# A change to a kernel

A Trainium2 kernel in raw Bass. Each change is traced through the code before it is run; then its result is given, and at the end why.

## The inputs

From the reference program:

~~~python
kernel_name = 'mk_seq_postln_d1_jaxref_r4_98ecc4'
~~~

The reference program's inputs, by name, type and shape:

~~~text
L0_attn_hidden: float32 [8, 512, 512]
L0_attn_time_decay: float32 [512]
L0_attn_time_first: float32 [512]
L0_attn_time_mix_key: float32 [1, 1, 512]
L0_attn_time_mix_value: float32 [1, 1, 512]
L0_attn_time_mix_receptance: float32 [1, 1, 512]
L0_attn_Wk: float32 [512, 512]
L0_attn_Wv: float32 [512, 512]
L0_attn_Wr: float32 [512, 512]
L0_attn_Wo: float32 [512, 512]
L0_ffn_router_w: float32 [8, 512]
L0_ffn_down_w: float32 [8, 16, 512]
L0_ffn_up_w: float32 [8, 512, 16]
~~~

## The kernel

This version passes the check below. Parts that the changes do not touch are left out, as marked.

~~~python
import math
from contextlib import ExitStack
import concourse.bass as bass
from concourse import mybir
F32 = mybir.dt.float32
F32R = mybir.dt.float32r
ALU = mybir.AluOpType
ACT = mybir.ActivationFunctionType
AX = mybir.AxisListType
NB, T, H = 8, 512, 512
C = H // 128
NT = T // 128
# ... lines 13 to 15 left out
U = NB * C
LAST = NB - 1
# ... lines 18 to 24 left out
def rwkv_moe_postln(nc, x, xt, vec, wk, wv, wr, wo, dr, up, tri, out):
    with ExitStack() as ctx:
# ... lines 27 to 46 left out
        KH, KL = sb("KH", [128, C, T], F32R), sb("KL", [128, C, T], F32R)
        VH, VL = sb("VH", [128, C, T], F32R), sb("VL", [128, C, T], F32R)
        RH, RL = sb("RH", [128, C, T], F32R), sb("RL", [128, C, T], F32R)
# ... lines 50 to 54 left out
        JUNK = sb("JUNK", [128, T])
# ... lines 56 to 71 left out
        PK = [bank("PK0"), bank("PK1")]
        PV, PR = bank("PV"), bank("PR")
        PP, PH, PT, PU = bank("PP"), bank("PH"), bank("PT"), bank("PU")
# ... lines 75 to 77 left out
        def full(b, which, c):
            if b == 0:
                flat = [h[:, :, :].rearrange("p n h -> p (n h)")[:, 0:T] for h in (DR, *HS)]
                return ((RW[:, 2, :], flat[0], JUNK[:, :], KT[:, NKT - 1, :]), [RW[:, 3 + i, :] for i in range(C)],
# ... lines 82 to 91 left out
            return slice(i, i + 1)
        STEPS = [(b, 0, NT) for b in range(LAST)] + [(LAST, 0, NT // 2), (LAST, NT // 2, NT)]
        spare = EX[:, :, :].rearrange("p a t -> p (a t)")
        def step_of(t):
            b, n = divmod(t, NT)
            return b + (b == LAST and n >= NT // 2)
        class Part:
            def __init__(self, k):
                self.b, lo, hi = STEPS[k]
                self.tiles, self.n = range(NT * self.b + lo, NT * self.b + hi), hi - lo
                tail = self.b == LAST
                hs = spare[:, 0:NT * HD].rearrange("p (n h) -> p n h", n=NT) if tail else HS[self.b % 2]
                gs = spare[:, 640:736].rearrange("p (i e) -> p i e", i=3) if tail else GS
                gm = spare[:, 768:780].rearrange("p (i n) -> p i n", i=3) if tail else GM
                own = KT[:, 2:4, :] if k == LAST - 1 else X1T
                s1, s2, pairs = (M, DEN, NUM) if tail else (own[:, 0, :], own[:, 1, :], own[:, 1, :])
                self.s1, self.s2 = (a[:, EI * lo:EI * hi] for a in (s1, s2))
                self.gt, self.eq = (pairs[:, o + E * E * lo:o + E * E * hi] for o in (0, 256))
                self.hs = hs[:, lo:hi, :]
# ... lines 111 to 117 stand in the diff
        def tail_bank(t, *banks):
            return banks[t % NT][:, :]
        def projected_at(t):
            if t // NT == LAST:
                return tail_bank(t, PP, PT, PK[0], PH)
            return (PU if t // NT == LAST - 1 and t % 2 else PP)[:, :]
        def turned_at(t):
            return tail_bank(t, PK[1], PV, PK[1], PV) if t // NT == LAST else PT[:, :]
        def x1t_at(t):
            b, n = divmod(t, NT)
            if b == LAST:
                return D[:, :, 128 * n:128 * n + 128]
            if b == 0:
                return AGT[:, :].rearrange("p (c t) -> p c t", c=C)
            return X1T[:, 2 + t % 2, :].rearrange("p (c t) -> p c t", c=C)
        def hidden_at(t):
            return ((PR, PP)[t % 2] if t // NT == LAST else PH)[:, 0:HD]
        def up_at(t):
            if t // NT == LAST:
# ... lines 137 to 143 stand in the diff
        def normalised(t):
            return t + 1 - sum(m <= t for m in FINISHED)
        def squared(t, measured):
            return t + 1 - sum(m <= t for m in measured)
        def hs_at(t):
            p = PARTS[step_of(t)]
            return p.hs[:, t - p.tiles[0], :]
        FIRST, SPLIT = NT, NT * LAST
        ODD = 3 * C
        def by_pool(n):
            return n - (n >= ODD)
        def rw_at(u):
            b, c = divmod(u, C)
            return 2 * (C - 1) - c if b % 2 else c
        def half_at(b, c):
            return C - 1 - c if b % 2 else c
        def first_mix(which, c):
            return c + 1 + C * which if which == 2 else c + 1 + 2 * which + 2 * (c >= 2)
        def halved(t):
# ... lines 163 to 165 left out
        q = sems("vec ws00 ws01 ws02 ws10 ws11 ws12 ws20 ws21 ws22 wo dr up tri out0 out1 out2 out3 xt0 xt1 xt2 xt3 xn0 xn1 xn2 xn3 xm0 xm1 xm2 xm3 "
                 "rh rl7 woh wol wol1 th tl cm idn etd td cc hw lwk lwv lwr z0 om y "
                 "d kt hi lo k v r kc vc rc m w rl eb ea eq den p num bb c e rr t g ln f rw "
                 "wo_ res st1 mv1 sq1 lv1 rs1 nm1 nrp tr x1t h hc gx gm gd gr gs gw gt ge gq ga gk gg "
                 "sa se sl sg sh agd agt agc up_ res2 st2 mv2 sq2 lv2 rs2 nrm2 fin fina upx upm upc uph upl upt utc agl rl1")
# ... lines 171 to 178 left out
        def batch(b):
            return 0 <= b < NB
# ... lines 181 to 185 left out
        def _(eng):
# ... lines 187 to 190 left out
            def load_xn(b, n):
                if b == LAST:
                    eng.wait_ge(q["kt"], 3 * C * NB)
# ... lines 194 to 205 left out
            def load_w(dst, src, s, lo=0, hi=H):
                eng.dma_start(dst[:, :, lo:hi], src.rearrange("(c p) n -> p c n", p=128)[:, :, lo:hi])\
# ... lines 208 to 214 left out
            for i, (lo, hi) in enumerate(((0, 128), (128, 256), (256, H))):
                if i:
                    load_w(X1T, wk, f"ws0{i}", lo, hi)
                load_w(XN[0], wv, f"ws1{i}", lo, hi)
                load_w(XN[1], wr, f"ws2{i}", lo, hi)
# ... lines 220 to 237 left out
            for b in range(1, LAST):
                if b == LAST - 1:
                    eng.wait_ge(q["lo"], by_pool(3 * C * (LAST - 1) + C + 2))
# ... lines 241 to 257 left out
            for n in range(NT):
                eng.wait_ge(q[f"out{n}"], 16 * NB)
        @block.tensor
        def _(eng):
# ... lines 262 to 269 left out
            def split(dst, weights, high, low, u, which, freed):
# ... lines 271 to 277 left out
                for c in range(C):
                    if first:
                        eng.wait_ge(q["hi"], C * (3 * (b - 1) + which) + c + 1)
# ... lines 281 to 284 left out
                    elif first:
                        eng.wait_ge(q["lo"], by_pool(C * (3 * (b - 1) + which) + c + 1))
# ... lines 287 to 290 left out
            def key(u):
                if u >= 2:
                    eng.wait_ge(q["num"], u - 1)
                last = split(PK[u % 2], (WKH, WKL), KH, KL, u, 0, "kc") if u >= C else whole(PK[u % 2], X1T, u, 0)
# ... lines 295 to 311 left out
            def project(t):
# ... lines 313 to 315 left out
                else:
                    eng.wait_ge(q["res"], t - (b == LAST - 1 and n > 0))
                if b == LAST - 1 and n == 1:
                    eng.wait_ge(q["res2"], NT * (LAST - 2))
# ... lines 320 to 336 left out
            def project_high(t):
                n = t % NT
                if n == 0:
                    eng.wait_ge(q["res"], NT * LAST)
                elif n == 1:
                    eng.wait_ge(q["x1t"], NT * LAST)
                elif n == 2:
# ... lines 344 to 356 left out
            def turn(t):
                b, n = divmod(t, NT)
                if t == 0:
                    eng.wait_ge(q["idn"], 1)
                elif b < LAST:
                    eng.wait_ge(q["x1t"], t)
                elif n == 0:
                    eng.wait_ge(q["num"], U)
                elif n == 1:
                    eng.wait_ge(q["c"], U)
                else:
                    eng.wait_ge(q["x1t"], t - 1)
                eng.wait_ge(q["nrp"], t + 1)
                for c in range(C):
                    last = eng.transpose(turned_at(t)[:, 128 * c:128 * c + 128],
                                         xn_at(t)[:, 128 * c:128 * c + 128], IDN[:, :])
                last.then_inc(q["tr"], 1)
            def hidden(t):
                b, n = divmod(t, NT)
                if t == 0:
                    eng.wait_ge(q["dr"], 16)
# ... lines 378 to 384 stand in the diff
                    eng.wait_ge(q["hc"], t)
                eng.wait_ge(q["x1t"], t + 1)
                for c in range(C):
                    last = eng.matmul(hidden_at(t), x1t_at(t)[:, c, :], DR[:, c, :],
                                      start=(c == 0), stop=(c == C - 1))
                last.then_inc(q["h"], 1)
            def ffn_turn(k):
# ... lines 392 to 402 stand in the diff
                    eng.wait_ge(q["res2"], NT * k)
                for n in range(p.n):
                    o = slice(128 * n, 128 * n + 128)
                    last = eng.transpose(p.turned_at[:, o], p.s2[:, o], IDN[:, :])
                last.then_inc(q["agt"], 1)
            def ffn_up(t):
                b, n = divmod(t, NT)
                k = step_of(t)
                o = 128 * (t - PARTS[k].tiles[0])
                if t == 0:
                    eng.wait_ge(q["uph"], 1)
                    eng.wait_ge(q["upl"], 1)
# ... lines 415 to 430 stand in the diff
                    eng.wait_ge(q["res2"], t)
                if k < LAST - 1:
                    eng.matmul(up_at(t), AGH[:, o:o + 128], UPH[:, :], start=True, stop=False)
                    eng.matmul(up_at(t), AGH[:, o:o + 128], UPL[:, :], start=False, stop=False)
                    last = eng.matmul(up_at(t), AGL[:, o:o + 128], UPH[:, :], start=False, stop=True)
                else:
                    eng.wait_ge(q["utc"], 1)
                    last = eng.matmul(up_at(t), PARTS[k].agt[:, o:o + 128], UPT, start=True, stop=True)
                last.then_inc(q["up_"], 1)
            eng.wait_ge(q["z0"], 1)
            for n in (T, T, T, T // 2):
                eng.matmul(PP[:, 0:n], RW[:, 0, 0:128], RW[:, 0, 0:n], start=True, stop=True)
            key(0)
            value(0)
            key(1)
            for s in SLOTS:
                b, j = divmod(s, C)
                t2, t3 = NT * (b - 2), NT * (b - 3)
                now, past = tiles_of(s), tiles_of(s - 1)
# ... lines 450 to 456 left out
                if j == 0 and batch(b - 3):
                    ffn_up(t3 + 3)
# ... lines 459 to 461 left out
                if j == 3 and s < U - 1 and batch(b - 2):
                    ffn_up(t2 + 1)
                if j == 2 and s < U - 2 and batch(b - 2):
                    ffn_turn(b - 2)
# ... lines 466 to 471 left out
                if j == 3 and s < U - 1 and batch(b - 2):
                    ffn_up(t2 + 2)
                if s < U - 1:
                    value(s + 1)
                for t in past[:1]:
                    hidden(t)
                for t in past[1:] if s < U - 1 else []:
                    turn(t)
                for t in now[1:]:
                    project(t)
                for t in past[1:] if s == U - 3 else []:
                    hidden(t)
                if s == U - 2:
                    ffn_turn(b - 2)
                if j == 2 and s < U - 2 and batch(b - 2):
                    ffn_up(t2)
            t5, t6, t7 = (NT * (LAST - i) for i in (2, 1, 0))
            hidden(t6 + 3)
            for t in range(t7, t7 + 3):
                project_high(t)
            for t in range(t7, t7 + 3):
# ... lines 493 to 514 stand in the diff
            ffn_up(t6 + 2)
            ffn_turn(LAST + 1)
            ffn_up(t6 + 3)
            for t in range(t7, NT * NB):
                ffn_up(t)
        @block.scalar
        def _(eng):
            eng.preload_act_table_set(TABLES)
            def act(s, *a, **k):
                eng.activation(*a, **k).then_inc(q[s], 1)
            def decay_gates(u):
                j, w, ex = u % C, PK[u % 2], EX
                eng.wait_ge(q["w"], u + 1)
                if u:
                    eng.wait_ge(q["num"], u)
                    eng.wait_ge(q["bb"], u)
                    eng.wait_ge(q["e"], u)
                if u == 0:
                    eng.wait_ge(q["cc"], 2)
                act("rl", ex[:, 0, :], w[:, :], ACT.Relu, scale=-1.0)
                act("rl", ex[:, 1, :], w[:, :], ACT.Relu, bias=QB[:, j:j + 1], scale=-1.0)
                act("rl", w[:, :], w[:, :], ACT.Relu)
            def decay_exps(u):
                w, ex = PK[u % 2], EX
# ... lines 539 to 554 left out
            def highs(b, which, chunks=range(C)):
                high, done, freed = ((KH, "k", "kc"), (VH, "v", "vc"), (RH, "r", "rc"))[which]
                for c in chunks:
                    eng.wait_ge(q["kt"], C * (3 * b + which) + c + 1)
                    if b > 1 and c < C - 1:
                        eng.wait_ge(q[freed], (C - 1) * (b - 2) + c + 1)
                    elif b > 1:
                        eng.wait_ge(q[done], C * b)
                    act("hi", high[:, c, :], full(b, which, c), ACT.Copy)
            def spread(t):
                if t in MEASURED1:
                    i = MEASURED1.index(t)
                    eng.wait_ge(q["mv1"], i + 1)
                    act("lv1", LV1[:, col(t)], MV[:, 5 + i, 1:2], ACT.Ln, bias=EPS)
                else:
                    eng.wait_ge(q["res"], t + 1)
                    act("sq1", JUNK[:, :], xn_at(t), ACT.Square, bias=SUM1[:, col(t)], scale=-float(H),
                        accum_out=SQ1[:, col(t)])
                    eng.wait_ge(q["sq1"], squared(t, MEASURED1))
                    act("lv1", LV1[:, col(t)], SQ1[:, col(t)], ACT.Ln, bias=EPS, scale=float(H) ** -3)
                eng.wait_ge(q["lv1"], t + 1)
                act("rs1", RS1[:, col(t)], LV1[:, col(t)], ACT.Exp, scale=-0.5)
            def spread2(t, n=1):
                cols = slice(col(t).start, col(t).start + n)
                if t in MEASURED:
                    i = MEASURED.index(t)
                    eng.wait_ge(q["mv2"], i + n)
                    eng.activation(LV2[:, cols], MV[:, i:i + n, 1], ACT.Ln, bias=EPS).then_inc(q["lv2"], n)
                else:
                    for u in range(t, t + n):
                        eng.wait_ge(q["res2"], u + 1)
                        act("sq2", JUNK[:, :] if u == t else KT[:, 0, :], xn_at(u), ACT.Square, accum_out=SQ2[:, col(u)])
                    eng.wait_ge(q["sq2"], squared(t + n - 1, MEASURED))
                    eng.activation(LV2[:, cols], SQ2[:, cols], ACT.Ln, bias=EPS, scale=1.0 / H).then_inc(q["lv2"], n)
                eng.wait_ge(q["lv2"], t + n)
                eng.activation(RS2[:, cols], LV2[:, cols], ACT.Exp, scale=-0.5).then_inc(q["rs2"], n)
            def square2(t, junk):
                eng.wait_ge(q["res2"], t + 1)
                act("sq2", junk, xn_at(t), ACT.Square, accum_out=SQ2[:, col(t)])
            def root2(t, n):
                cols = slice(col(t).start, col(t).start + n)
                eng.wait_ge(q["sq2"], squared(t + n - 1, MEASURED))
                eng.activation(LV2[:, cols], SQ2[:, cols], ACT.Ln, bias=EPS, scale=1.0 / H).then_inc(q["lv2"], n)
                eng.wait_ge(q["lv2"], t + n)
                eng.activation(RS2[:, cols], LV2[:, cols], ACT.Exp, scale=-0.5).then_inc(q["rs2"], n)
            def turned(t):
                eng.wait_ge(q["tr"], t + 1)
                if t == NT * LAST:
                    eng.wait_ge(q["lo"], by_pool(3 * C * LAST))
                elif t == FIRST:
                    eng.wait_ge(q["wol"], 1)
                    eng.wait_ge(q["wol1"], 1)
                elif t and t < FIRST:
                    eng.wait_ge(q["h"], t)
                elif FIRST + 2 <= t < NT * LAST:
                    eng.wait_ge(q["h"], t - 1)
                act("x1t", x1t_at(t), turned_at(t).rearrange("p (c t) -> p c t", c=C), ACT.Copy)
# ... lines 612 to 622 left out
            def hidden_copy(t):
                eng.wait_ge(q["h"], t + 1)
                act("hc", hs_at(t), hidden_at(t), ACT.Copy)
            def ffn_in(k):
                p = PARTS[k]
                eng.wait_ge(q["hc"], p.tiles[-1] + 1)
                eng.wait_ge(q["agd"], min(k, LAST))
                if k < LAST - 1:
                    eng.wait_ge(q["up_"], NT * k)
                elif k == LAST - 1:
                    eng.wait_ge(q["lo"], by_pool(3 * C * LAST))
                act("sa", p.tiled(p.s1), p.hs[:, :, 0:EI], ACT.Relu, bias=CLIP)
                eng.wait_ge(q["gd"], k + 1)
                act("gx", p.gs[0], p.gs[0], ACT.Exp)
                eng.wait_ge(q["sa"], k + 1)
                act("se", p.s1, p.s1, ACT.Exp, scale=-1.0)
                eng.wait_ge(q["se"], k + 1)
                act("sl", p.s1, p.s1, ACT.Ln, bias=1.0, scale=math.exp(CLIP))
                eng.wait_ge(q["sl"], k + 1)
                act("sg", p.s1, p.s1, ACT.Exp, scale=-1.0)
            def ffn_out(k):
                p = PARTS[k]
                eng.wait_ge(q["agt"], k + 1)
                if k < LAST - 1:
                    eng.wait_ge(q["up_"], NT * k)
                elif k == LAST - 1:
                    eng.wait_ge(q["rw"], U)
                act("agc", p.agt, p.turned_at, ACT.Copy)
# ... lines 651 to 677 left out
            for s in SLOTS:
# ... lines 679 to 684 left out
                for t in past[1:]:
                    spread(t)
                if j == 0 and batch(b - 3):
                    spread2(t3 + 2)
                if j == 3 and s < U - 1 and batch(b - 2):
                    spread2(t2)
                if j == 2 and batch(b + 1):
                    highs(b + 1, 0)
                if j == 3 and batch(b + 1):
                    highs(b + 1, 1, range(2, C))
                if k is not None and s < U - 1:
                    ffn_in(k)
                if j == 2 and s < U - 2 and batch(b - 2):
                    ffn_out(b - 2)
                if s == U - 1:
                    last_highs(2)
                receptance(s)
                if s == U - 1:
                    hidden_copy(NT * LAST - 1)
                for t in past[:1]:
                    turned(t)
                if j == 3 and b and batch(b + 1):
                    highs(b + 1, 2, range(1))
# ... lines 708 to 717 stand in the diff
                if j == 3 and b and batch(b + 1):
                    highs(b + 1, 2, range(1, C - 1))
                for t in past[1:]:
                    turned(t)
                if s < U - 1:
                    decay_exps(s + 1)
                if s == 0:
                    high_weights(2)
                if j == 3 and b and batch(b + 1):
                    highs(b + 1, 2, range(C - 1, C))
                for t in now[:1] if j == 3 and b < LAST else []:
                    halve(t + 1)
                for t in past[:1]:
                    hidden_copy(t)
                if j == 3 and s < U - 1 and batch(b - 2):
                    spread2(t2 + 1)
                for t in now[:1]:
                    spread(t)
                for t in now[:1] if j < 3 and 1 < b < LAST else []:
                    halve(t + 1)
                if j == 2 and batch(b + 1):
                    highs(b + 1, 1, range(2))
                if s == C:
                    eng.wait_ge(q["wo"], 16)
                    act("woh", WOH[:, :, :], X1T[:, :, :], ACT.Copy)
# ... lines 743 to 749 stand in the diff
                if s == 2 * C + 1:
                    eng.wait_ge(q["upc"], 1)
                    eng.wait_ge(q["h"], NT)
                    act("uph", UPH[:, :], UP[:, :], ACT.Copy)
                for t in past[1:] if s < U - 2 else []:
                    hidden_copy(t)
                if s == U - 2:
                    last_highs(0, 1)
                    ffn_out(b - 2)
            t5, t6, t7 = (NT * (LAST - i) for i in (2, 1, 0))
            last_highs(3)
# ... lines 761 to 782 stand in the diff
            ffn_out(LAST + 1)
            spread2(t6, 2)
            spread2(t6 + 2, 2)
            spread2(t7, 2)
            spread2(t7 + 2)
            spread2(t7 + 3)
            eng.wait_ge(q["rs2"], NT * NB)
            act("fina", xn_at(t7 + 3), xn_at(t7 + 3), ACT.Copy, scale=RS2[:, col(t7 + 3)])
            eng.wait_ge(q["fina"], 1)
            eng.dma_start(out[LAST, 128 * 3:128 * 4, :], xn_at(t7 + 3)).then_inc(q["out3"], 16)
        @block.vector
        def _(eng):
            def scan_max(u):
                j = u % C
                eng.wait_ge(q["k"], u + 1)
                eng.wait_ge(q["w"], u)
                eng.tensor_tensor_scan(M[:, 1:T + 1], TD[:, j:j + 1].to_broadcast([128, T]), PK[u % 2][:, :], NEG,
                                       ALU.add, ALU.max).then_inc(q["m"], 1)
            def lead(u):
                j, pk = u % C, PK[u % 2]
# ... lines 803 to 805 left out
            def scan_den(u):
# ... lines 807 to 809 left out
                eng.tensor_tensor_scan(DEN[:, 1:T + 1], PK[u % 2][:, :], EX[:, 0, :], 0.0, ALU.mult, ALU.add)\
# ... lines 811 to 820 left out
            def scan_num(u):
                eng.wait_ge(q["p"], u + 1)
                eng.wait_ge(q["c"], u)
                eng.tensor_tensor_scan(NUM[:, 1:T + 1], PK[u % 2][:, :], EX[:, 0, :], 0.0, ALU.mult, ALU.add)\
# ... lines 825 to 845 left out
            def mix(b, which, c):
                eng.wait_ge(q["d"], C * (b - 1) + c + 1)
                if which < 2:
                    i = C * (2 * (b - 1) + which) + c
                    if i >= NKT:
                        eng.wait_ge(q["lo"], by_pool(C * (3 * ((i - NKT) // (2 * C))) + (i - NKT) % (2 * C) + 1))
# ... lines 852 to 860 left out
            def mixes(b, which, *chunks):
                if batch(b):
                    for c in chunks:
                        mix(b, which, c)
            def residual(t):
                b, n = divmod(t, NT)
                if b == LAST:
                    eng.wait_ge(q[f"xt{n}"], 16 * (NB + 1))
# ... lines 869 to 871 left out
                eng.scalar_tensor_tensor(out=xn_at(t), in0=projected_at(t), scalar=1.0, in1=xn_at(t), op0=ALU.mult,
                                         op1=ALU.add, accum_out=SUM1[:, col(t)]).then_inc(q["res"], 1)
            def residual2(t):
                eng.wait_ge(q["up_"], t + 1)
                eng.tensor_tensor(xn_at(t), up_at(t), xn_at(t), ALU.add).then_inc(q["res2"], 1)
            def moments(t):
                i = MEASURED1.index(t)
                eng.wait_ge(q["res"], t + 1)
# ... lines 880 to 885 left out
            def moments2(t):
                i = MEASURED.index(t)
                eng.wait_ge(q["res2"], t + 1)
# ... lines 889 to 893 left out
            def gate_scores(k):
                p = PARTS[k]
# ... lines 896 to 900 left out
            def gate_top(k):
                p = PARTS[k]
                def pick(i):
                    return p.hs[:, :, EI:HD].unsqueeze(i).to_broadcast([128, p.n, E, E])
                gt, eq = (g.rearrange("p (n e f) -> p n e f", n=p.n, e=E) for g in (p.gt, p.eq))
                tri = TRI[:, :].rearrange("p (e f) -> p e f", e=E).unsqueeze(1).to_broadcast([128, p.n, E, E])
                if k == 0:
                    eng.wait_ge(q["tri"], 16)
                if k < LAST:
                    eng.wait_ge(q["agd"], k)
                if k < LAST - 1:
                    eng.wait_ge(q["up_"], NT * k)
                elif k == LAST - 1:
                    eng.wait_ge(q["lo"], by_pool(3 * C * LAST))
                eng.tensor_tensor(eq, pick(2), pick(3), ALU.is_equal).then_inc(q["ge"], 1)
                eng.tensor_tensor(gt, pick(2), pick(3), ALU.is_gt).then_inc(q["gt"], 1)
                eng.wait_ge(q["ge"], k + 1)
                eng.tensor_tensor(eq, eq, tri, ALU.mult).then_inc(q["gq"], 1)
                eng.wait_ge(q["gx"], k + 1)
                eng.tensor_reduce(p.gm[1], p.tiled(p.gs[0]), AX.X, ALU.add).then_inc(q["gs"], 1)
                eng.wait_ge(q["gq"], k + 1)
                eng.wait_ge(q["gt"], k + 1)
                eng.tensor_tensor(p.gt, p.gt, p.eq, ALU.add).then_inc(q["ga"], 1)
                eng.wait_ge(q["gs"], k + 1)
                eng.reciprocal(p.gm[2], p.gm[1]).then_inc(q["gr"], 1)
                eng.wait_ge(q["ga"], k + 1)
                eng.tensor_reduce(p.tiled(p.gs[2]), gt, AX.X, ALU.add).then_inc(q["gk"], 1)
                eng.wait_ge(q["gr"], k + 1)
                eng.tensor_tensor(p.tiled(p.gs[1]), p.tiled(p.gs[0]), over(p.gm[2], p.n), ALU.mult)\
                   .then_inc(q["gw"], 1)
                eng.wait_ge(q["gw"], k + 1)
                eng.wait_ge(q["gk"], k + 1)
                eng.scalar_tensor_tensor(out=p.gs[2], in0=p.gs[2], scalar=2.0, in1=p.gs[1],
                                         op0=ALU.is_lt, op1=ALU.mult).then_inc(q["gg"], 1)
            def gated_low(k):
# ... lines 936 to 945 stand in the diff
                eng.tensor_tensor(o, a, p.gs[2].unsqueeze(2).to_broadcast([128, p.n * E, I]), ALU.mult)\
                   .then_inc(q["agd"], 1)
            eng.memset(RW[:, 0, :], 0.0).then_inc(q["z0"], 1)
            eng.memset(M[:, 0:1], NEG).then_inc(q["z0"], 1)
            eng.memset(DEN[:, 0:1], 0.0).then_inc(q["z0"], 1)
            eng.memset(NUM[:, 0:1], 0.0).then_inc(q["z0"], 1)
            eng.wait_ge(q["z0"], 4)
            eng.wait_ge(q["vec"], 16)
            eng.tensor_scalar(KEPT, VEC[:, 2:5, :], -1.0, 1.0, ALU.mult, ALU.add).then_inc(q["om"], 1)
            eng.wait_ge(q["etd"], 1)
            eng.tensor_scalar(TD, NTD, -1.0, None, ALU.mult).then_inc(q["td"], 1)
            eng.wait_ge(q["td"], 1)
            eng.tensor_tensor(CC, TD, VEC[:, 1, :], ALU.add).then_inc(q["cc"], 1)
            eng.wait_ge(q["cc"], 1)
            eng.tensor_scalar(QB, CC, -1.0, CLIP, ALU.mult, ALU.add).then_inc(q["cc"], 1)
            first_mixes(0, 0, 1)
            first_mixes(1, 0, 1)
            first_mixes(0, 2, 3)
            first_mixes(1, 2, 3)
            scan_max(0)
            lead(0)
            first_mixes(2, 0, 1, 2, 3)
            for s in SLOTS:
                b, j = divmod(s, C)
                t2, t3 = NT * (b - 2), NT * (b - 3)
                now, past = tiles_of(s), tiles_of(s - 1)
                k = gated(s)
                scan_den(s)
                value_kept(s)
                if s == C:
                    eng.wait_ge(q["hi"], ODD)
                    eng.tensor_tensor(RL[:, C - 1, :], full(1, 2, C - 1), RH[:, C - 1, :].bitcast(F32), ALU.subtract)\
                       .then_inc(q["rl1"], 1)
# ... lines 979 to 984 stand in the diff
                    residual2(t3 + 3)
                if j == 3 and s < U - 1 and batch(b - 2):
                    residual2(t2 + 1)
                if j == 1 and b:
                    mixes(b + 1, 0, 3)
                if j == 3 and b:
                    mixes(b + 1, 2, 0)
                if j == 2 and s < U - 2 and batch(b - 2):
                    gated_low(b - 2)
                if C - 1 <= s < C * LAST:
                    gate(s)
                if s < U - 1:
                    scan_max(s + 1)
                    lead(s + 1)
                if k is not None and s < U - 1:
                    gate_top(k)
                if j == 3 and b:
                    mixes(b + 1, 2, 1)
                if not C - 1 <= s < C * LAST:
                    gate(s)
                if s == 0:
                    mixes(1, 0, 0, 1, 2, 3)
# ... lines 1007 to 1013 stand in the diff
                    eng.wait_ge(q["woh"], 1)
                    eng.tensor_tensor(WOL[:, 2:4, :], X1T[:, 2:4, :], WOH[:, 2:4, :].bitcast(F32), ALU.subtract)\
                       .then_inc(q["wol1"], 1)
                weigh(s)
                for t in now[:1]:
                    residual(t)
                if j == 0 and b:
                    mixes(b + 1, 0, 0, 1, 2)
                if j == 2:
                    mixes(b + 1, 1, *(range(C) if b else (3,)))
                    if s < U - 2 and batch(b - 2):
                        residual2(t2)
                if j == 3:
                    if b == 0:
                        mixes(b + 1, 2, 1, 2, 3)
                    if s < U - 1 and batch(b - 2):
                        residual2(t2 + 2)
                if s < U - 2 and gated(s + 1) is not None:
                    gate_scores(gated(s + 1))
            t5, t6, t7 = (NT * (LAST - i) for i in (2, 1, 0))
# ... lines 1034 to 1056 stand in the diff
            residual2(t7 + 1)
            residual2(t7 + 2)
            moments2(t7 + 2)
            residual2(t7 + 3)
            moments2(t7 + 3)
            finish(t7 + 2)
        @block.gpsimd
        def _(eng):
            def difference(b, c):
                eng.wait_ge(q[f"xt{c}"], 16 * (b + 1))
                if b >= 2:
                    n = 3 * C * (b - 2) + 2 * C + c + 1
                    eng.wait_ge(q["lo"], by_pool(n))
                    if n == ODD:
                        eng.wait_ge(q["rl1"], 1)
                eng.tensor_tensor(D[:, c, :], XT[:, c, 1:T + 1], XT[:, c, 0:T], ALU.subtract).then_inc(q["d"], 1)
            def lows(b, which, chunks=range(C)):
                hi, lo = ((KH, KL), (VH, VL), (RH, RL))[which]
                for c in chunks:
                    if C * (3 * (b - 1) + which) + c + 1 == ODD:
                        continue
                    eng.wait_ge(q["hi"], C * (3 * (b - 1) + which) + c + 1)
                    eng.tensor_tensor(lo[:, c, :], full(b, which, c), hi[:, c, :].bitcast(F32), ALU.subtract)\
                       .then_inc(q["lo"], 1)
            def silu(k):
                p = PARTS[k]
                eng.wait_ge(q["sg"], k + 1)
                eng.tensor_tensor(p.tiled(p.s1), p.tiled(p.s1), p.hs[:, :, 0:EI], ALU.mult).then_inc(q["sh"], 1)
                eng.wait_ge(q["sh"], k + 1)
                eng.wait_ge(q["gg"], k + 1)
                a, o = (s.rearrange("p (n i) -> p n i", i=I) for s in (p.s1, p.s2))
                eng.tensor_tensor(o, a, p.gs[2].unsqueeze(2).to_broadcast([128, p.n * E, I]), ALU.mult)\
                   .then_inc(q["agd"], 1)
# ... lines 1090 to 1107 left out
            def normalise(t):
                i = MEASURED1.index(t) if t in MEASURED1 else None
                total, scale = (SUM1[:, col(t)], -1.0 / H) if i is None else (MV[:, 5 + i, 0:1], -1.0)
                eng.wait_ge(q["rs1"], t + 1)
                eng.tensor_scalar(NM1[:, col(t)], total, RS1[:, col(t)], scale, ALU.mult, ALU.mult)\
                   .then_inc(q["nm1"], 1)
                eng.wait_ge(q["nm1"], t + 1)
                eng.tensor_scalar(xn_at(t), xn_at(t), RS1[:, col(t)], NM1[:, col(t)], ALU.mult, ALU.add)\
                   .then_inc(q["nrp"], 1)
            def normalise2(t):
                eng.wait_ge(q["rs2"], t + 1)
                eng.tensor_scalar(xn_at(t), xn_at(t), RS2[:, col(t)], ZERO[:, :], ALU.mult, ALU.add)\
                   .then_inc(q["nrm2"], 1)
# ... lines 1121 to 1133 left out
            for s in SLOTS:
# ... lines 1135 to 1140 left out
                for t in past[1:]:
                    normalise(t)
# ... lines 1143 to 1158 left out
                if j == 0 and batch(b - 3):
                    normalise2(t3 + 2)
# ... lines 1161 to 1168 left out
                if j == 3 and batch(b - 2) and s < U - 1:
                    normalise2(t2)
                if j == 3 and batch(b + 1):
                    lows(b + 1, 2)
                if gated(s) is not None and s < U - 1:
                    silu(gated(s))
# ... lines 1175 to 1178 left out
                for t in now[:1]:
                    normalise(t)
                for t in now[:1] if j < 3 and 1 < b < LAST else []:
                    low_of_tile(t + 1)
                if j == 2 and batch(b + 1):
                    lows(b + 1, 1, range(2))
                if j == 0 and batch(b - 3):
                    normalise2(t3 + 3)
                if j == 3 and batch(b - 2) and s < U - 1:
                    normalise2(t2 + 1)
                if s == 2 * C:
                    eng.wait_ge(q["upx"], 1)
                    eng.tensor_scalar(NMU[:, :], SUMU[:, :], -1.0 / H, None, ALU.mult).then_inc(q["upm"], 1)
                    eng.wait_ge(q["upm"], 1)
                    eng.tensor_scalar(UP[:, :], UP[:, :], NMU[:, :], None, ALU.add).then_inc(q["upc"], 1)
                if s == 2 * C + 1:
                    eng.wait_ge(q["uph"], 1)
                    eng.tensor_tensor(UPL[:, :], UP[:, :], UPH[:, :].bitcast(F32), ALU.subtract).then_inc(q["upl"], 1)
                if s == U - 3:
                    eng.wait_ge(q["upt"], 16)
                    eng.tensor_scalar(UPT, UPT, NMU[:, :], None, ALU.add).then_inc(q["utc"], 1)
                if s == U - 2:
# ... lines 1201 to 1211 stand in the diff
           L0_attn_time_mix_value, L0_attn_time_mix_receptance, L0_attn_Wk, L0_attn_Wv, L0_attn_Wr,
           L0_attn_Wo, L0_ffn_router_w, L0_ffn_down_w, L0_ffn_up_w):
    import numpy as np
    import concourse.bacc as bacc
    from concourse.bass_utils import run_bass_kernel_spmd
    x = np.ascontiguousarray(L0_attn_hidden)
    rows = [np.asarray(a).reshape(C, 128) for a in
            (L0_attn_time_decay, L0_attn_time_first, L0_attn_time_mix_key, L0_attn_time_mix_value,
             L0_attn_time_mix_receptance)]
    down = np.asarray(L0_ffn_down_w).reshape(EI, H)
    arrays = {
        "x": x,
        "xt": np.ascontiguousarray(x.transpose(0, 2, 1)),
        "vec": np.ascontiguousarray(np.stack(rows).transpose(2, 0, 1)),
        "wk": np.ascontiguousarray(L0_attn_Wk),
        "wv": np.ascontiguousarray(L0_attn_Wv),
        "wr": np.ascontiguousarray(L0_attn_Wr),
        "wo": np.ascontiguousarray(L0_attn_Wo),
        "dr": np.ascontiguousarray(np.concatenate([down, np.asarray(L0_ffn_router_w)]).T),
# ... lines 1231 to 1236 left out
    out = nc.dram_tensor("out_0", (NB, T, H), F32, kind="ExternalOutput").ap()
# ... lines 1238 to 1240 left out
~~~

## The check

Each version is built for the chip and then run in the instruction-level simulator with its race detector on. The run must end, and the outputs must be finite and agree with the reference within bounds. A version can fail by a data race, a semaphore race, a deadlock, NaN or inf, wrong values, a read of memory that it has not written, or a refusal by the build. The simulator fills memory that was never written with NaN and refuses most reads of bytes that still belong to an earlier tile.

## Change 1, to the kernel above

~~~diff
--- before.py
+++ after.py
@@ -111,7 +111,7 @@
                 self.gs = [gs[:, i, E * lo:E * hi] for i in range(3)]
                 self.gm = [gm[:, i, lo:hi] for i in range(3)]
                 self.agt = (DQ if tail else NU if k == LAST - 1 else AGH)[:, 128 * lo:128 * hi]
-                self.turned_at = ((PK[0], PH)[lo // 2] if tail else PP if k == LAST - 1 else PU)[:, 0:128 * (hi - lo)]
+                self.turned_at = ((PK[0], PH)[lo // 2] if tail else PT if k == LAST - 1 else PU)[:, 0:128 * (hi - lo)]
             def tiled(self, a):
                 return a.rearrange("p (n h) -> p n h", n=self.n)
         PARTS = [Part(k) for k in range(len(STEPS))]
@@ -137,7 +137,7 @@
                 return tail_bank(t, PT, PK[0], PK[1], PV)
             if t // NT == LAST - 1:
                 return tail_bank(t, PV, PR, PP, PU)
-            return tail_bank(t, PU, PT, PK[0], PU) if t // NT == LAST - 2 else PU[:, :]
+            return tail_bank(t, PU, PH, PK[0], PU) if t // NT == LAST - 2 else PU[:, :]
         MEASURED = [NT * (LAST - 2) + 1, NT * LAST + 2, NT * LAST + 3]
         MEASURED1 = [NT * LAST + 1, NT * LAST + 3]
         FINISHED = [NT * LAST + 2, NT * LAST + 3]
@@ -378,7 +378,7 @@
                 if b == LAST and n == 0:
                     eng.wait_ge(q["rw"], U)
                 elif b == LAST and n == 1:
-                    eng.wait_ge(q["agc"], LAST)
+                    eng.wait_ge(q["res"], NT * LAST + 1)
                 elif b == LAST:
                     eng.wait_ge(q["hc"], t - 1)
                 elif t:
@@ -392,11 +392,11 @@
                 p = PARTS[k]
                 eng.wait_ge(q["agd"], k + 1)
                 if k > LAST:
-                    eng.wait_ge(q["res"], NT * NB)
+                    eng.wait_ge(q["res2"], NT * (LAST - 2) + 2)
                 elif k == LAST:
                     eng.wait_ge(q["res2"], NT * (LAST - 2) + 3)
                 elif k == LAST - 1:
-                    eng.wait_ge(q["res"], NT * LAST + 1)
+                    eng.wait_ge(q["res"], NT * LAST + 2)
                 elif k == LAST - 2:
                     eng.wait_ge(q["res"], NT * LAST)
                 else:
@@ -415,16 +415,14 @@
                 eng.wait_ge(q["agc"], k + 1)
                 if k < LAST - 1 and o == 0:
                     eng.wait_ge(q["agl"], k + 1)
-                if b == LAST and n == 0:
-                    eng.wait_ge(q["res2"], NT * (LAST - 2) + 2)
-                elif b == LAST and n == NT - 1:
+                if b == LAST and n == NT - 1:
                     eng.wait_ge(q["res2"], NT * (LAST - 1) + 1)
                 elif b == LAST - 1 and n == 0:
                     eng.wait_ge(q["x1t"], NT * LAST + 4)
                 elif b == LAST - 1 and n < NT - 1:
                     eng.wait_ge(q["hc"], NT * LAST + 2 + n)
                 elif b == LAST - 2 and 0 < n < NT - 1:
-                    eng.wait_ge(q["res"], NT * LAST + 1 + n)
+                    eng.wait_ge(q["res"], NT * LAST + 5 - n)
                 elif LAST - 2 <= b < LAST and n:
                     eng.wait_ge(q["res2"], NT * (LAST - 2) + (1 if b == LAST - 2 else NT))
                 elif b < LAST:
@@ -493,22 +491,22 @@
                 project_low(t)
             for t in range(t7, t7 + 3):
                 project_rest(t)
-            ffn_up(t5)
             project_high(t7 + 3)
             project_low(t7 + 3)
             project_rest(t7 + 3)
+            ffn_up(t5)
             turn(t7)
-            ffn_turn(LAST - 1)
+            ffn_up(t5 + 1)
             turn(t7 + 1)
             hidden(t7)
-            ffn_up(t5 + 1)
             turn(t7 + 2)
+            ffn_turn(LAST - 1)
             hidden(t7 + 1)
-            ffn_up(t5 + 2)
             turn(t7 + 3)
             hidden(t7 + 2)
+            ffn_up(t5 + 2)
+            hidden(t7 + 3)
             ffn_up(t5 + 3)
-            hidden(t7 + 3)
             ffn_up(t6)
             ffn_turn(LAST)
             ffn_up(t6 + 1)
@@ -708,10 +706,14 @@
                 if C - 1 <= s < C * LAST:
                     log_g(s)
                     factor(s)
+                if s == 3:
+                    highs(1, 2, range(1))
                 for t in now[1:]:
                     halve(t)
                 if s < U - 1:
                     decay_gates(s + 1)
+                if s == 3:
+                    highs(1, 2, range(1, 2))
                 if not C - 1 <= s < C * LAST:
                     log_g(s)
                     factor(s)
@@ -743,7 +745,7 @@
                 if j == 0 and batch(b - 3):
                     spread2(t3 + 3)
                 if s == 3:
-                    highs(1, 2)
+                    highs(1, 2, range(2, C))
                 if s == 2 * C:
                     eng.wait_ge(q["up"], 16)
                     act("upx", JUNK[:, :], UP[:, :], ACT.Copy, accum_out=SUMU[:, :])
@@ -761,22 +763,23 @@
             ffn_in(LAST - 1)
             spread(t7)
             spread(t7 + 1)
+            spread(t7 + 2)
             turned(t7)
-            spread(t7 + 2)
-            ffn_out(LAST - 1)
-            spread2(t5)
+            spread(t7 + 3)
             turned(t7 + 1)
             hidden_copy(t7)
-            spread(t7 + 3)
             turned(t7 + 2)
+            ffn_out(LAST - 1)
             hidden_copy(t7 + 1)
             ffn_in(LAST)
             turned(t7 + 3)
             hidden_copy(t7 + 2)
+            square2(t5, JUNK[:, :])
+            hidden_copy(t7 + 3)
+            ffn_in(LAST + 1)
+            root2(t5, 1)
             spread2(t5 + 1)
             square2(t5 + 2, JUNK[:, :])
-            hidden_copy(t7 + 3)
-            ffn_in(LAST + 1)
             ffn_out(LAST)
             square2(t5 + 3, KT[:, 0, :])
             root2(t5 + 2, 2)
@@ -936,10 +939,12 @@
                 eng.wait_ge(q["agc"], k + 1)
                 eng.tensor_tensor(AGL[:, :], PARTS[k].turned_at, AGH[:, :].bitcast(F32), ALU.subtract)\
                    .then_inc(q["agl"], 1)
-            def silu(k):
+            def silu_of(k):
                 p = PARTS[k]
                 eng.wait_ge(q["sg"], k + 1)
                 eng.tensor_tensor(p.tiled(p.s1), p.tiled(p.s1), p.hs[:, :, 0:EI], ALU.mult).then_inc(q["sh"], 1)
+            def silu_gated(k):
+                p = PARTS[k]
                 eng.wait_ge(q["sh"], k + 1)
                 eng.wait_ge(q["gg"], k + 1)
                 a, o = (s.rearrange("p (n i) -> p n i", i=I) for s in (p.s1, p.s2))
@@ -979,6 +984,8 @@
                 scan_num(s)
                 value_now(s)
                 numerator(s)
+                if s == 3:
+                    mixes(1, 2, 0)
                 for t in past[1:]:
                     residual(t)
                 if j == 0 and batch(b - 3):
@@ -1007,7 +1014,7 @@
                 if j == 2:
                     mixes(b + 1, 1, *(() if b else (0, 1, 2)))
                 if j == 3:
-                    mixes(b + 1, 2, *((2, 3) if b else (0,)))
+                    mixes(b + 1, 2, *((2, 3) if b else ()))
                 if s == U - 1:
                     gate_scores(LAST - 1)
                 if s == C + 1:
@@ -1034,23 +1041,26 @@
             gated_low(LAST - 2)
             gate_top(LAST - 1)
             residual(t7)
-            silu(LAST - 1)
             residual(t7 + 1)
             moments(t7 + 1)
             residual(t7 + 2)
-            residual2(t5)
+            silu_of(LAST - 1)
             residual(t7 + 3)
             moments(t7 + 3)
+            silu_gated(LAST - 1)
+            residual2(t5)
             residual2(t5 + 1)
             moments2(t5 + 1)
             gate_scores(LAST)
+            gate_top(LAST)
+            silu_of(LAST)
+            silu_gated(LAST)
             residual2(t5 + 2)
-            gate_top(LAST)
-            silu(LAST)
             residual2(t5 + 3)
             gate_scores(LAST + 1)
             gate_top(LAST + 1)
-            silu(LAST + 1)
+            silu_of(LAST + 1)
+            silu_gated(LAST + 1)
             for n in range(NT):
                 residual2(t6 + n)
             residual2(t7)
@@ -1201,11 +1211,9 @@
                     last_lows(0, 1)
             t5, t6, t7 = (NT * (LAST - i) for i in (2, 1, 0))
             last_lows(3)
-            for n in range(NT - 1):
+            for n in range(NT):
                 normalise(t7 + n)
-            normalise2(t5)
-            normalise(t7 + 3)
-            for t in range(t5 + 1, NT * NB):
+            for t in range(t5, NT * NB):
                 if t not in FINISHED:
                     normalise2(t)
 def kernel(L0_attn_hidden, L0_attn_time_decay, L0_attn_time_first, L0_attn_time_mix_key,
~~~

### Trace

1. Hunks in order.
- `Part.turned_at` for k=6 moves from PP to PT.
- `up_at`: tile 21 moves from PT to PH.
- `hidden(29)` waits `res` 29 instead of `agc` 7.
- `ffn_turn`: k=8 waits `res2` 22 and k=6 waits `res` 30.
- `ffn_up`: the wait for tile 28 goes; tiles 21 and 22 wait `res` 33-n.
- The PE tail is reordered.
- ACT slot 3: `highs(1,2)` is split into chunks 0, 1 and 2-3.
- The ACT tail is reordered, and `spread2(t5)` becomes `square2` plus a later `root2`.
- Vector: `silu` is split in two, `mixes(1,2,0)` comes earlier in slot 3, and the tail is reordered.
- Pool: `normalise(31)` goes before `normalise2(20)`.

2. Constants: NT=4, LAST=7, U=32; t5=20, t6=24, t7=28. New PE tail with banks: project 28/29/30/31 into PP/PT/PK0/PH; up 20 PU; turn 28 PK1; up 21 PH; turn 29 PV; hidden 28 PR; turn 30 PK1; ffn_turn(6) PT; hidden 29 PP; turn 31 PV; hidden 30 PR; up 22 PK0; hidden 31 PP; up 23 PU; up 24 PV; ffn_turn(7) PK0; up 25 PR; up 26 PP; ffn_turn(8) PH; up 27 PU; up 28..31 PT, PK0, PK1, PV. The Trainium skill's PSUM page makes two engines on one bank and quadrant an error, so each reuse needs a wait on the previous reader.

3. PT: is ffn_turn(6) ordered after residual(29), which reads PT? `eng.wait_ge(q["res"], NT * LAST + 2)` is 30, and residual(29) is the thirtieth increment. Next, up 28 lost its own wait. It has k=7 and `eng.wait_ge(q["agc"], k + 1)` gives 8, later than the seventh increment, from ffn_out(6), which reads PT. The removed wait protected tile 21's old place in PT, and tile 21 is now in PH. Closed.

4. PH: up 21 waits `NT * LAST + 5 - n` = 32, which is residual(31), the reader of PH. ffn_turn(8) waits `res2` 22, which is residual2(21), the new reader. No other bank user falls between. project(31) into PH was moved ahead of up 20; did up 20 carry an order for it? The previous PH reader is `hidden_copy(NT * LAST - 1)` in slot 31. up 20 waits `agc` 6 and `agl` 6, and ffn_out(5) is in slot 30, before that copy on ACT. Those two waits did not cover hidden_copy(27). The n==3 wait of `project_high` is left out and unchanged, so the move removes no visible protection there.

5. PK0, PP, PR and the rest. up 22: n=2 gives `res` 31, residual(30), reader of PK0. ffn_turn(7) waits `res2` 23, residual2(22). up 29 waits `agc` 8, the copy out of PK0. hidden(29) in PP waits `res` 29, residual(28); PP no longer holds ffn_turn(6), so `agc` 7 is not needed. hidden(30) and hidden(31) wait `hc` 29 and 30. up 23 in PU waits `res2` 21; up 24 in PV waits `x1t` 32; up 25 waits `hc` 31; up 26 `hc` 32; up 27 `res2` 24; up 31 `res2` 25. up 30 in PK1 waits `agc` 9, and on ACT ffn_out(8) follows turned(30). All closed.

6. Does the new tail deadlock? Vector: residual 28, 29, moments, 30, silu_of(6), 31, moments, silu_gated(6), residual2 20, 21, moments2, gate_scores(7), gate_top(7), silu 7, residual2 22, 23, gate 8.
- silu_of(6) needs `sg` 7 from ffn_in(6), which ACT issues before the spreads; that needs gate_scores(6), from slot 31.
- spread(31) on ACT needs `mv1` 2, from moments(31), which depends on nothing later on ACT.
- up 21 needs `res` 32. residual(31) needs the projection, earlier on PE.
- ffn_turn(6) needs `agd` 7 from silu_gated(6), which is after residual(31). ffn_out(6) then releases ACT to hidden_copy(29).
- gate_scores(7) needs tiles 28 and 29. residual2(20) and (21), ahead of it, need ups 20 and 21, issued early on PE.
- ffn_in(7) needs `gd` 8, from gate_scores(7); gate_top(7) needs `gx` 8 back. No vector instruction in between waits on later ACT work.
- hidden(31) needs turned(31), after ffn_in(7). residual2(23) needs up 23, after hidden(31). ffn_in(8) needs `gd` 9, after residual2(23); nothing before that needs ffn_in(8).
- ffn_out(7) follows spread2(21) and square2(22), needing `mv2` 1 and `res2` 23, both earlier on Vector.
No cycle.

7. ACT counts. square2(20) raises `sq2`; `squared(20, MEASURED)` = 21. root2(20,1) waits 21 and raises `lv2` to 21, then spread2(21) waits 22. root2(22,2) waits 24 - 1 = 23. Is JUNK overwritten without order? square2(22) follows root2's wait on `sq2` 21, and spread(30) waits its `sq1` before square2(20). Ordered.

8. Pool: `normalise` runs 28..31, needing `rs1` 32 from spread(31), then normalise2(20) needs `rs2` 21. spread(31) does not wait on Pool's normalise2. root2(20) comes after ffn_in(8), and no PE, ACT or Vector tail step reached before it needs normalise2(20). `nrp` rises in tile order.

9. Split silu. `silu_of` writes `p.s1` and raises `sh`; `silu_gated` waits `sh` k+1 and `gg` k+1. For k=6, s2 shares `own[:, 1, :]` with gt/eq: `gg` waits `gk`, which follows the reads. For k=7 and 8 the slices of M, DEN and NUM are disjoint through `lo`. Pool keeps its own `silu`; every printed vector call is renamed.

10. Slot 3: is mix order kept? By slot 2 the mixes for batch 1, which 0 and 1, are issued (`kt` 20), so mixes(1,2,0) makes 21 and chunks 1-3 follow after weigh. `highs(1,2,range(1))` waits 4·5+1 = 21, now issued before scan_max(4). `hi` order: highs(1,1,range(2,C)) precedes it, then chunks 0, 1, 2-3; the other calls are guarded by `and b`, so nothing is doubled.

11. Chunk 1's copy sits after decay_gates(4) and waits `kt` 22, which Vector makes after scan_max(4), lead(4) and weigh(3). Does any of these need decay_exps(4), which ACT issues later? decay_gates(4) waits `w` 5 from lead(4), ahead of it. The exponentials feed `scan_den(4)`, next slot. gate(3) is in its early place, and weigh(3) uses factor(3), issued before the copy. The bodies of `weigh`, `lead` and `mix` for which=2 are left out. `difference` waits for the which=2 `lo` before rewriting D, consistent with an in-place result in D whose readers come earlier on Vector. No printed line closes a cycle.

12. Every relocated bank has a wait naming its last visible reader, and the tail's waits form no cycle. The riskiest new access is tile 21 in PH, closed by `NT * LAST + 5 - n` = 32, followed by ffn_turn(8) closed by `res2` 22. The remaining doubt lies in unprinted waits of slot 3 and of `project_high`. The forecast is a pass.

Verdict before the run: it passes the check (chance of passing: 85 in 100).

### Result

The version passed the check. It also gave the right result on a Trainium2 chip.

## Why change 1 passed

A near version deadlocked:

~~~text
DeadlockException: Deadlock detected!
simulate(): machine quiescent with 38 timeline(s) still parked — deadlock:
  core 0 I-231: parked on SemWait { wait: SyncWait { sync_type: semaphore, id: 217, ant_name: Some("s_nrm2"), wait_mode: sem_ge_imm, wait_value: Some(21), wait_reg: None }, receive_overhead_ns: 0 }
  core 0 I-2609: parked on SemWait { wait: SyncWait { sync_type: semaphore, id: 185, ant_name: Some("s_nrp"), wait_mode: sem_ge_imm, wait_value: Some(32), wait_reg: None }, receive_overhead_ns: 29 }
[cut]
~~~

From that version to this one:

~~~diff
--- before.py
+++ after.py
@@ -1212,9 +1212,7 @@
             t5, t6, t7 = (NT * (LAST - i) for i in (2, 1, 0))
             last_lows(3)
-            for n in range(NT - 1):
+            for n in range(NT):
                 normalise(t7 + n)
-            normalise2(t5)
-            normalise(t7 + 3)
-            for t in range(t5 + 1, NT * NB):
+            for t in range(t5, NT * NB):
                 if t not in FINISHED:
                     normalise2(t)
~~~

The easiest place to break was Pool's tail. This change moves the root of tile 20 to `root2(t5, 1)` on ACT, behind `hidden_copy(t7 + 3)` and `ffn_in(LAST + 1)`. `for n in range(NT):` therefore has to finish `normalise(31)` before Pool reaches `normalise2(20)`.

The near version kept `normalise2(t5)` ahead of `normalise(t7 + 3)`, and the code then closes a circle:
- `normalise2(20)` waits `rs2` 21.
- `rs2` 21 comes from `root2(t5, 1)`, behind `hidden_copy(31)` on ACT.
- That copy waits `h` 32, and `hidden(31)` waits `x1t` 32.
- `turned(31)` waits on `turn(31)`, which waits `nrp` 32.
- Only `normalise(31)` can raise it, and Pool is held in front of it.

The message fits: I-2609 is parked on `s_nrp` 32, the wait in `turn(31)`. I-231 is parked on `s_nrm2` 21, likely the store of tile 20, a downstream victim. Pool's own wait on `rs2` is not among the uncut lines.

The deciding rule comes from the code: an in-order queue must not wait on work that needs a later entry of that queue. In the kernel before the change, `spread2(t5)` stood ahead of `spread(t7 + 3)` on ACT, so the old Pool order was sound.

The trace in hindsight. The forecast was right. Step 8 decided it: it placed `root2(20)` after `ffn_in(8)` and found that no earlier PE, ACT or Vector tail step needs `normalise2(20)`. It did not spell out the circle that the old order would have made.



Step 4's "did not cover hidden_copy(27)" rested on left-out lines: `agl` 6 follows `gate_scores(LAST - 1)` on Vector, whose body is not printed and which likely waits for that copy. Step 11 rested on the unprinted bodies of `weigh`, `lead` and `mix`. The pass settles the doubts over slot 3 and `project_high` for the simulator; the chip run reports a right result.

To carry over. When a change delays a producer on one engine's queue, check each other in-order queue that waits on it: nothing behind that wait may be needed to reach the producer, as `normalise(31)` was here.
